# A change to a kernel

A Trainium2 kernel in Tile for eight cores. Each change is traced through the code before it is run; then its result is given, and at the end why.

## The inputs

From the reference program:

~~~python
kernel_name = 'mk_metaformer_d1_conv_nchw256_r2_97c587'
~~~

The reference program's inputs, by name, type and shape, before any split over the cores:

~~~text
x: bfloat16 [8, 128, 32, 32]
L0_conv_wq: bfloat16 [256, 128, 1, 1]
L0_conv_wk: bfloat16 [256, 128, 3, 3]
L0_conv_wv: bfloat16 [256, 128, 3, 3]
L0_conv_mix: bfloat16 [8, 8]
L0_conv_wo: bfloat16 [256, 256, 1, 1]
L0_conv_bo: bfloat16 [256]
L0_ffn_Wr: bfloat16 [128, 8]
L0_ffn_br: bfloat16 [8]
L0_ffn_ln_g: bfloat16 [8, 128]
L0_ffn_ln_b: bfloat16 [8, 128]
L0_ffn_W1: bfloat16 [8, 128, 512]
L0_ffn_b1: bfloat16 [8, 512]
L0_ffn_W2: bfloat16 [8, 512, 128]
L0_ffn_b2: bfloat16 [8, 128]
~~~

## The kernel

This version passes the check below.

~~~python
import numpy as np
from concourse import bass, mybir
F32 = mybir.dt.float32
BF16 = mybir.dt.bfloat16
ACT = mybir.ActivationFunctionType
ALU = mybir.AluOpType
AX = mybir.AxisListType
C, H, W, N = 128, 32, 32, 1024
HEADS, DH = 8, 32
SCALE = DH ** -0.5
E_EXP, HID = 8, 512
BC = 24.0
BMAX = 36.0
def input_shard_spec():
    return {"x": (("core_a", "core_b", "hbm"), None, None, None)}
def _tables():
    half = C // 2
    inv = 1.0 / 10000.0 ** (np.arange(0, half, 2, dtype=np.float32) / half)
    hs = np.linspace(-1.0, 1.0, H).astype(np.float32)
    sh = hs[:, None] * inv[None, :]
    pw = np.broadcast_to(sh.T[:, None, :], (C // 4, H, W))
    ph = np.broadcast_to(sh.T[:, :, None], (C // 4, H, W))
    s = np.concatenate([pw, ph], 0)
    sinu = 2.0 * np.concatenate([np.sin(s), np.cos(s)], 0).reshape(C, N)
    seq = np.linspace(-1.0, 1.0, H)[:, None]
    scales = np.logspace(0.0, np.log(5.0) / np.log(2.0), DH // 4, base=2.0)
    fr = seq * scales[None, :] * np.pi
    xs = np.broadcast_to(fr[:, None, :], (H, H, DH // 4))
    ys = np.broadcast_to(fr[None, :, :], (H, H, DH // 4))
    sin = np.concatenate([np.sin(xs), np.sin(ys)], -1).reshape(N, DH // 2)
    cos = np.concatenate([np.cos(xs), np.cos(ys)], -1).reshape(N, DH // 2)
    sin = np.tile(np.repeat(sin, 2, -1).T, (4, 1))
    cos = np.tile(np.repeat(cos, 2, -1).T, (4, 1))
    ident = np.eye(128)
    rot = np.zeros((128, 128))
    for i in range(0, 128, 2):
        rot[i + 1, i] = -1.0
        rot[i, i + 1] = 1.0
    blk = np.zeros((128, 4))
    for h in range(4):
        blk[h * 32:(h + 1) * 32, h] = 1.0
    import ml_dtypes
    bf = ml_dtypes.bfloat16
    iota = np.tile(np.arange(8), (128, 1))
    cen = ident - 1.0 / 128.0
    small = np.concatenate([ident, rot, cen, blk], 1).astype(bf)
    fl = np.concatenate([ident, iota], 1).astype(np.float32)
    return sinu.astype(bf), np.concatenate([cos, sin], 1).astype(bf), small, fl
def kernel(tc, ins, outs):
    nc = tc.nc
    out = outs[0]
    sinu_np, cs_np, small_np, fl_np = _tables()
    sinu_d = nc.inline_tensor(sinu_np, name="tab_sinu")
    cs_d = nc.inline_tensor(cs_np, name="tab_cs")
    small_d = nc.inline_tensor(small_np, name="tab_small")
    fl_d = nc.inline_tensor(fl_np, name="tab_fl")
    import contextlib
    PE = mybir.EngineType.PE
    with contextlib.ExitStack() as st:
        cp = st.enter_context(tc.sbuf_pool(name="const", bufs=1))
        wp = st.enter_context(tc.sbuf_pool(name="work", bufs=2))
        ep = st.enter_context(tc.sbuf_pool(name="epool", bufs=32))
        pst = st.enter_context(contextlib.ExitStack())
        pp = pst.enter_context(tc.sbuf_pool(name="pro", bufs=1))
        st.enter_context(tc.manual_schedule(engines={PE}))
        cur = {"stacks": [], "n": 0}
        def pools(*specs):
            es = contextlib.ExitStack()
            cur["stacks"].append(es)
            cur["n"] += 1
            for tag, b in specs:
                cur[tag] = es.enter_context(tc.psum_pool(name=f"ps{cur['n']}_{tag}", bufs=b, reuse_waits="tile"))
        def pool_pop():
            cur["stacks"].pop().close()
        def pt(tag, shape, dt=F32, name=None):
            return cur[tag].tile(shape, dt, name=name or tag, tag=tag)
        def psm(shape, dt=F32, name="ms"):
            return pt("ms", shape, dt, name)
        pools(("ms", 8))
        def mm(o, l, r, start, stop, **kw):
            nc.tensor.matmul(o, lhsT=l, rhs=r, start=start, stop=stop, **kw)
        ones128 = cp.tile([128, 128], BF16, name="ones128")
        nc.vector.memset(ones128[:], 1.0 / 128.0)
        dummy = cp.tile([128, 512], BF16, name="dummy")
        nc.vector.memset(dummy[:], 0.0)
        epsc = cp.tile([128, 1], F32, name="epsc")
        nc.vector.memset(epsc[:], 1e-6)
        x_sb = cp.tile([128, N], BF16, name="x_sb")
        x_d = ins["x"][0].rearrange("c h w -> c (h w)")
        nc.sync.dma_start(out=x_sb[:, 0:512], in_=x_d[:, 0:512])
        nc.scalar.dma_start(out=x_sb[:, 512:1024], in_=x_d[:, 512:1024])
        nc.scalar.preload_act_table_set("natural_log_exp_and_others")
        small = cp.tile([128, 388], BF16, name="small")
        nc.sync.dma_start(out=small[:], in_=small_d[:, :])
        ident, rot, cen, blk = small[:, 0:128], small[:, 128:256], small[:, 256:384], small[:, 384:388]
        wk_sb = pp.tile([128, 2, 128, 9], BF16, name="wk_sb")
        wv_sb = pp.tile([128, 2, 128, 9], BF16, name="wv_sb")
        wk_d = ins["L0_conv_wk"].rearrange("(t o) c a b -> t o c (a b)", o=128)
        wv_d = ins["L0_conv_wv"].rearrange("(t o) c a b -> t o c (a b)", o=128)
        nc.sync.dma_start(out=wv_sb[:, 0], in_=wv_d[0])
        nc.sync.dma_start(out=wv_sb[:, 1], in_=wv_d[1])
        sinu = pp.tile([128, N], BF16, name="sinu")
        nc.sync.dma_start(out=sinu[:], in_=sinu_d[:, :])
        nc.sync.dma_start(out=wk_sb[:, 0], in_=wk_d[0])
        wq_sb = pp.tile([128, 2, 128], BF16, name="wq_sb")
        nc.sync.dma_start(out=wq_sb[:], in_=ins["L0_conv_wq"].rearrange("(t o) c a b -> o t (c a b)", o=128))
        cs = pp.tile([128, 2, N], BF16, name="cs")
        nc.sync.dma_start(out=cs[:], in_=cs_d.rearrange("p (t n) -> p t n", t=2))
        cosT, sinT = cs[:, 0], cs[:, 1]
        nc.sync.dma_start(out=wk_sb[:, 1], in_=wk_d[1])
        mixb = cp.tile([128, 64], BF16, name="mixb")
        nc.gpsimd.dma_start(out=mixb[:], in_=ins["L0_conv_mix"].rearrange("(o h) g -> o (h g)", o=1).to_broadcast([128, 64]))
        fl = cp.tile([128, 136], F32, name="fl")
        nc.sync.dma_start(out=fl[:], in_=fl_d[:, :])
        identf, iota8 = fl[:, 0:128], fl[:, 128:136]
        wo_sb = cp.tile([128, 2, 256], BF16, name="wo_sb")
        nc.sync.dma_start(out=wo_sb[:], in_=ins["L0_conv_wo"].rearrange("(t o) c a b -> o t (c a b)", o=128))
        w1_sb = cp.tile([128, 8, HID], BF16, name="w1_sb")
        nc.sync.dma_start(out=w1_sb[:], in_=ins["L0_ffn_W1"].rearrange("e d h -> d e h"))
        lg_sb = cp.tile([8, 128], BF16, name="lg_sb")
        nc.sync.dma_start(out=lg_sb[:], in_=ins["L0_ffn_ln_g"][:, :])
        lb_sb = cp.tile([8, 128], BF16, name="lb_sb")
        nc.sync.dma_start(out=lb_sb[:], in_=ins["L0_ffn_ln_b"][:, :])
        b1_sb = cp.tile([32, 128], BF16, name="b1_sb")
        nc.sync.dma_start(out=b1_sb[:], in_=ins["L0_ffn_b1"].rearrange("e (c p) -> (e c) p", p=128))
        b2_sb = cp.tile([8, 128], BF16, name="b2_sb")
        nc.sync.dma_start(out=b2_sb[:], in_=ins["L0_ffn_b2"][:, :])
        bo_sb = cp.tile([1, 256], BF16, name="bo_sb")
        nc.sync.dma_start(out=bo_sb[:], in_=ins["L0_conv_bo"].rearrange("(o n) -> o n", o=1))
        br_sb = cp.tile([128, 8], BF16, name="br_sb")
        nc.gpsimd.dma_start(out=br_sb[:], in_=ins["L0_ffn_br"].rearrange("(o n) -> o n", o=1).to_broadcast([128, 8]))
        wr_sb = cp.tile([128, 8], BF16, name="wr_sb")
        nc.sync.dma_start(out=wr_sb[:], in_=ins["L0_ffn_Wr"][:, :])
        w2_sb = cp.tile([128, 8, 4, 128], BF16, name="w2_sb")
        nc.sync.dma_start(out=w2_sb[:], in_=ins["L0_ffn_W2"].rearrange("e (c p) d -> p e c d", p=128))
        pads = [cp.tile([128, 34, 32], BF16, name=f"pad{d}") for d in range(3)]
        for d in range(3):
            nc.gpsimd.memset(pads[d][:], 0.0)
        ones1 = cp.tile([1, 128], BF16, name="ones1")
        nc.gpsimd.memset(ones1[:], 1.0)
        ones4 = cp.tile([4, 128], F32, name="ones4")
        nc.gpsimd.memset(ones4[:], SCALE * SCALE)
        neghalf = cp.tile([128, 4], F32, name="neghalf")
        nc.gpsimd.memset(neghalf[:], -0.5)
        wrf = cp.tile([128, 8], F32, name="wrf")
        nc.gpsimd.tensor_copy(out=wrf[:], in_=wr_sb[:])
        Vp = [cp.tile([128, 8, 258], BF16, name=f"Vp{j}") for j in range(8)]
        for jt in range(8):
            nc.gpsimd.memset(Vp[jt][:, :, 256:258], 1.0)
        mixrep = cp.tile([128, 64, 32], BF16, name="mixrep")
        vsb = cp.tile([128, 8, 256], BF16, name="vsb")
        nc.gpsimd.tensor_copy(out=mixrep[:], in_=mixb[:].unsqueeze(2).to_broadcast([128, 64, 32]))
        def warm(n, cols=512):
            w = psm([128, 512], name="warm")
            for _ in range(n):
                mm(w[:, 0:cols], ones128[:], dummy[:, 0:cols], True, True)
        wkT = pp.tile([128, 2, 9, 128], BF16, name="wkT")
        wvT = pp.tile([128, 9, 256], BF16, name="wvT")
        wqT = pp.tile([128, 2, 128], BF16, name="wqT")
        def evac(eng, o, i):
            if eng == 0:
                nc.vector.tensor_copy(out=o, in_=i)
            else:
                nc.scalar.copy(out=o, in_=i)
        def trans_wk(t, e, gs=(0, 1)):
            for g in gs:
                a, b = ((0, 5), (5, 9))[g]
                p = psm([128, b - a, 128], BF16)
                for tap in range(a, b):
                    nc.tensor.transpose(p[:, tap - a], wk_sb[:, t, :, tap], ident)
                evac(e[g], wkT[:, t, a:b], p[:])
        def trans_wv(t, e):
            for g, (a, b) in enumerate(((0, 5), (5, 9))):
                p = psm([128, b - a, 128], BF16)
                for tap in range(a, b):
                    nc.tensor.transpose(p[:, tap - a], wv_sb[:, t, :, tap], ident)
                evac(e[g], wvT[:, a:b, t * 128:(t + 1) * 128], p[:])
        xc = pp.tile([128, N], BF16, name="xc")
        sq = pp.tile([128, N], BF16, name="sq")
        rstd = pp.tile([128, N], BF16, name="rstd")
        lnv = pp.tile([128, N], F32, name="lnv")
        xn = pp.tile([128, N], BF16, name="xn")
        mps = {}
        def ln_mm(i):
            mps[i] = psm([128, 512])
            mm(mps[i][:], cen, x_sb[:, i * 512:(i + 1) * 512], True, True)
        def ln_mean(i):
            s = slice(i * 512, (i + 1) * 512)
            p = mps[i]
            nc.scalar.activation(out=sq[:, s], in_=p[:], func=ACT.Square)
            nc.vector.tensor_copy(out=xc[:, s], in_=p[:])
        def ln_var(i):
            s = slice(i * 512, (i + 1) * 512)
            r = slice(1 + 16 * i, 17 + 16 * i)
            p = psm([128, 512])
            mm(p[:], ones128[:], sq[:, s], True, True)
            nc.scalar.activation(out=lnv[:, s], in_=p[:], func=ACT.Ln, bias=epsc[:])
            nc.scalar.activation(out=rstd[:, s], in_=lnv[:, s], func=ACT.Exp, scale=-0.5)
            nc.vector.tensor_tensor(out=xn[:, s], in0=xc[:, s], in1=rstd[:, s], op=ALU.mult)
            nc.vector.tensor_tensor(
                out=pads[1][:, r, :], in0=xn[:, s].rearrange("p (h w) -> p h w", w=32),
                in1=sinu[:, s].rearrange("p (h w) -> p h w", w=32), op=ALU.add)
            nc.vector.tensor_copy(out=pads[0][:, r, 1:32], in_=pads[1][:, r, 0:31])
            evac(i, pads[2][:, r, 0:31], pads[1][:, r, 1:32])
        q_all = cp.tile([128, 2 * N], BF16, name="q_all")
        k_all = cp.tile([128, 2 * N], BF16, name="k_all")
        qr = [q_all[:, t * N:(t + 1) * N] for t in range(2)]
        kr = [k_all[:, t * N:(t + 1) * N] for t in range(2)]
        negB = [cp.tile([128, 1], F32, name=f"negB{t}") for t in range(2)]
        raw, rc, rs, sqq = {}, {}, {}, {}
        def conv_q(t, i, e):
            p = psm([128, 512])
            mm(p[:], wqT[:, t], pads[1][:, 1 + 16 * i:17 + 16 * i, :], True, True)
            rope_pre(t, 0, i, p, e)
        def conv_k(t, i, e):
            p = psm([128, 512])
            for tap in range(9):
                dy, dx = tap // 3, tap % 3
                mm(p[:], wkT[:, t, tap], pads[dx][:, dy + 16 * i:dy + 16 * i + 16, :], tap == 0, tap == 8)
            rope_pre(t, 1, i, p, e)
        def rope_pre(t, w, i, p, e):
            s = slice(i * 512, (i + 1) * 512)
            k = (t, w, i)
            raw[k] = pp.tile([128, 512], BF16, name="raw", bufs=2)
            rc[k] = pp.tile([128, 512], BF16, name="rc", bufs=3)
            rs[k] = pp.tile([128, 512], BF16, name="rs", bufs=3)
            sqq[k] = pp.tile([128, 512], BF16, name="sqq", bufs=4)
            evac(e, raw[k][:], p[:])
            nc.vector.tensor_tensor(out=rc[k][:], in0=raw[k][:], in1=cosT[:, s], op=ALU.mult)
            nc.vector.tensor_tensor(out=rs[k][:], in0=raw[k][:], in1=sinT[:, s], op=ALU.mult)
            nc.vector.tensor_tensor(out=sqq[k][:], in0=raw[k][:], in1=raw[k][:], op=ALU.mult)
        def rope_mm(t, w, i, e):
            s = slice(i * 512, (i + 1) * 512)
            k = (t, w, i)
            p = psm([128, 512])
            mm(p[:], ident, rc[k][:], True, False)
            mm(p[:], rot, rs[k][:], False, True)
            evac(e, (qr, kr)[w][t][:, s], p[:])
        nrm, mxs = {}, {}
        def norms(t):
            n_ps = psm([128, 2, 8, 4])
            for w in range(2):
                for i in range(8):
                    mm(n_ps[:, w, i], sqq[t, w, i // 4][:, (i % 4) * 128:(i % 4 + 1) * 128], blk, True, True, skip_group_check=True)
            mx = wp.tile([128, 2, 4], F32, name="mx")
            nc.vector.tensor_reduce(out=mx[:], in_=n_ps[:].rearrange("p w i h -> p w h i"), op=ALU.max, axis=AX.X)
            mxs[t] = mx
        def bound1(t):
            mt = psm([4, 2, 128])
            for w in range(2):
                nc.tensor.transpose(mt[:, w], mxs[t][:, w], identf)
            m2 = wp.tile([4, 2], F32, name="m2")
            nc.vector.tensor_reduce(out=m2[:], in_=mt[:], op=ALU.max, axis=AX.X)
            pr = wp.tile([4, 1], F32, name="pr")
            nc.vector.tensor_tensor(out=pr[:], in0=m2[:, 0:1], in1=m2[:, 1:2], op=ALU.mult)
            mxs[t] = pr
        def bound2(t):
            bp = psm([128, 1])
            mm(bp[:], ones4[:], mxs[t][:], True, True)
            nc.vector.tensor_scalar(out=negB[t][:], in0=bp[:], scalar1=-0.5 / BC, scalar2=-0.5 * BC, op0=ALU.mult, op1=ALU.add)
        Et = {}
        def dots(half, t, jt):
            dp = [pt("pd", [128, 2, 512]) for _ in range(2)]
            for r in range(4):
                mm(dp[r // 2][:, r % 2], kr[t][32 * r:32 * r + 32, jt * 128:(jt + 1) * 128],
                   qr[t][32 * r:32 * r + 32, half * 512:(half + 1) * 512], True, True, tile_position=(32 * r, 0))
            for g in range(2):
                e = ep.tile([128, 2, 512], BF16, name="E")
                nc.scalar.activation(out=e[:], in_=dp[g][:], func=ACT.Exp, scale=SCALE, bias=negB[t][:])
                Et[half, t, jt, g] = e
        vhold = {}
        def vconv(jt, tag="av", part=None):
            if part != 1:
                vhold[jt] = pt(tag, [128, 256])
            vps = vhold[jt]
            for tap in range(*((0, 9), (0, 5), (5, 9))[0 if part is None else part + 1]):
                dy, dx = tap // 3, tap % 3
                mm(vps[:], pads[dx][:, dy + 4 * jt:dy + 4 * jt + 4, :].rearrange("p h w -> p (h w)"), wvT[:, tap], tap == 0, tap == 8)
            if part != 0:
                nc.vector.tensor_copy(out=vsb[:, jt], in_=vps[:])
                vscale(jt, 0, nc.vector)
                vscale(jt, 1, nc.gpsimd)
        def vscale(jt, t, eng):
            eng.tensor_tensor(
                out=Vp[jt][:, 4 * t:4 * t + 4, 0:256], in0=vsb[:, jt].unsqueeze(1).to_broadcast([128, 4, 256]),
                in1=mixrep[:, 32 * t:32 * t + 32].rearrange("p (h g) d -> p h (g d)", h=4), op=ALU.mult)
        acc = cp.tile([128, 4, 256], F32, name="acc")
        accb = cp.tile([128, 16, 256], BF16, name="accb")
        def chain(half, t, i4, r):
            it = half * 4 + i4
            h = t * 4 + r
            o = pt("av", [128, 257])
            for jt in range(8):
                mm(o[:], Et[half, t, jt, r // 2][:, r % 2, i4 * 128:(i4 + 1) * 128], Vp[jt][:, h, 0:257], jt == 0, jt == 7)
            rec = wp.tile([128, 1], F32, name="rec")
            nc.vector.reciprocal(out=rec[:], in_=o[:, 256:257])
            if h == 0:
                nc.vector.tensor_scalar(out=acc[:, i4], in0=o[:, 0:256], scalar1=rec[:], scalar2=None, op0=ALU.mult)
            else:
                dst = accb[:, it] if h == 7 else acc[:, i4]
                nc.vector.scalar_tensor_tensor(out=dst, in0=o[:, 0:256], scalar=rec[:], in1=acc[:, i4], op0=ALU.mult, op1=ALU.add)
        def chains(half, t):
            return [(lambda i4=i4, r=r: chain(half, t, i4, r)) for i4 in range(4) for r in range(4)]
        blkf = cp.tile([128, 4], F32, name="blkf")
        nc.gpsimd.tensor_copy(out=blkf[:], in_=blk)
        flag_f = cp.tile([128, 1], F32, name="flag_f")
        flag_i = cp.tile([128, 1], mybir.dt.int32, name="flag_i")
        def make_flag():
            nc.vector.tensor_tensor(out=flag_f[:], in0=negB[0][:], in1=negB[1][:], op=ALU.min)
            nc.vector.tensor_scalar(out=flag_f[:], in0=flag_f[:], scalar1=-BMAX, scalar2=None, op0=ALU.is_lt)
            nc.vector.tensor_copy(out=flag_i[:], in_=flag_f[:])
        def fallback(facc, it, t):
            for r in range(4):
                qm = lp.tile([128, 2, 128], BF16, name="xnn")
                nc.vector.tensor_scalar(out=qm[:, 0], in0=q_all[:, bass.ds(t * 1024 + it * 128, 128)], scalar1=blkf[:, r:r + 1], scalar2=None, op0=ALU.mult)
                d = pt("pd", [128, 2, 512])
                for jh in range(2):
                    mm(d[:, jh], qm[:, 0], k_all[:, bass.ds(t * 1024 + jh * 512, 512)], True, True)
                nm = lp.tile([128, 1], F32, name="fnm")
                nc.vector.tensor_reduce(out=nm[:], in_=d[:].rearrange("p a b -> p (a b)"), op=ALU.max, axis=AX.X)
                nc.vector.tensor_scalar(out=nm[:], in0=nm[:], scalar1=-SCALE, scalar2=None, op0=ALU.mult)
                ee = lp.tile([128, 4, 256], BF16, name="hT", bufs=3)
                e = ee[:].rearrange("p c (j n) -> p (c j) n", n=128)
                ef = lp.tile([128, 4, 256], BF16, name="hT", bufs=3)
                eT = ef[:].rearrange("p c (j n) -> p (c j) n", n=128)
                nc.scalar.activation(out=ee[:].rearrange("p a b -> p (a b)"), in_=d[:].rearrange("p a b -> p (a b)"), func=ACT.Exp, scale=SCALE, bias=nm[:])
                p = psm([128, 8, 128], BF16)
                for jt in range(8):
                    nc.tensor.transpose(p[:, jt], e[:, jt], ident)
                nc.vector.tensor_copy(out=eT, in_=p[:])
                o = pt("av", [128, 257])
                for jt in range(8):
                    mm(o[:], eT[:, jt], Vp[jt][:, bass.ds(t * 4 + r, 1), 0:257].rearrange("p a d -> p (a d)"), jt == 0, jt == 7)
                rec = lp.tile([128, 1], F32, name="frec")
                nc.vector.reciprocal(out=rec[:], in_=o[:, 256:257])
                nc.vector.scalar_tensor_tensor(out=facc, in0=o[:, 0:256], scalar=rec[:], in1=facc, op0=ALU.mult, op1=ALU.add)
        woT = cp.tile([128, 2, 256], BF16, name="woT")
        lgT = cp.tile([128, 8], F32, name="lgT")
        lbT = cp.tile([128, 8], BF16, name="lbT")
        b1T = cp.tile([128, 32], F32, name="b1T")
        b1r = cp.tile([128, 32], F32, name="b1r")
        xT = cp.tile([128, 8, 128], BF16, name="xT")
        def prep1():
            p = psm([128, 2, 2, 128], BF16)
            for k in range(2):
                for t in range(2):
                    nc.tensor.transpose(p[:, k, t], wo_sb[:, t, k * 128:(k + 1) * 128], ident)
            nc.vector.tensor_copy(out=woT[:], in_=p[:].rearrange("p k t o -> p k (t o)"))
        def prep0():
            p = psm([128, 8, 128], BF16)
            for i in range(8):
                nc.tensor.transpose(p[:, i], x_sb[:, i * 128:(i + 1) * 128], ident)
            nc.vector.tensor_copy(out=xT[:], in_=p[:])
        def prep2():
            p = psm([128, 48], BF16)
            nc.tensor.transpose(p[:, 0:8], lg_sb[:], ident[0:8, 0:8])
            nc.tensor.transpose(p[:, 8:16], lb_sb[:], ident[0:8, 0:8])
            nc.tensor.transpose(p[:, 16:48], b1_sb[:], ident[0:32, 0:32])
            nc.vector.tensor_copy(out=lgT[:], in_=p[:, 0:8])
            nc.vector.tensor_copy(out=lbT[:], in_=p[:, 8:16])
            nc.vector.tensor_copy(out=b1r[:], in_=p[:, 16:48])
        def prep3():
            p = psm([128, 32])
            for e in range(8):
                for c in range(4):
                    mm(p[:, e * 4 + c:e * 4 + c + 1], w1_sb[:, e, c * 128:(c + 1) * 128], lbT[:, e:e + 1], True, True, skip_group_check=True)
            nc.vector.tensor_tensor(out=b1T[:], in0=p[:], in1=b1r[:], op=ALU.add)
            for e in range(8):
                nc.gpsimd.tensor_scalar(out=w1_sb[:, e], in0=w1_sb[:, e], scalar1=lgT[:, e:e + 1], scalar2=1.0, op0=ALU.mult, op1=ALU.mult)
        warm(8)
        ln_mm(0)
        ln_mm(1)
        with tc.high_priority():
            ln_mean(0)
        ln_mean(1)
        prep0()
        with tc.high_priority():
            ln_var(0)
        trans_wv(0, (0, 0))
        ln_var(1)
        trans_wv(1, (0, 0))
        trans_wk(0, (0, 0))
        p = psm([128, 2, 128], BF16)
        for t in range(2):
            nc.tensor.transpose(p[:, t], wq_sb[:, t], ident)
        nc.scalar.copy(out=wqT[:], in_=p[:])
        vconv(0, "ms")
        conv_k(0, 0, 1)
        conv_q(0, 0, 1)
        conv_k(0, 1, 1)
        conv_q(0, 1, 1)
        rope_mm(0, 1, 0, 1)
        rope_mm(0, 0, 0, 1)
        vconv(1, "ms")
        rope_mm(0, 1, 1, 1)
        norms(0)
        rope_mm(0, 0, 1, 1)
        trans_wk(1, (1, 1), (0,))
        bound1(0)
        trans_wk(1, (1, 1), (1,))
        bound2(0)
        pool_pop()
        pools(("av", 2), ("ms", 2))
        pools(("pd", 2))
        dots(0, 0, 0)
        conv_k(1, 0, 0)
        dots(0, 0, 1)
        vconv(2)
        conv_q(1, 0, 0)
        dots(0, 0, 2)
        conv_k(1, 1, 0)
        dots(0, 0, 3)
        vconv(3)
        conv_q(1, 1, 0)
        rope_mm(1, 1, 0, 0)
        dots(0, 0, 4)
        vconv(4)
        rope_mm(1, 0, 0, 0)
        rope_mm(1, 1, 1, 0)
        dots(0, 0, 5)
        vconv(5)
        rope_mm(1, 0, 1, 0)
        norms(1)
        prep1()
        dots(0, 0, 6)
        vconv(6, "av")
        prep2()
        bound1(1)
        dots(0, 0, 7)
        vconv(7, "av")
        bound2(1)
        make_flag()
        prep3()
        pst.close()
        cp2 = st.enter_context(tc.sbuf_pool(name="late", bufs=1, reuse_waits="tile"))
        lp = st.enter_context(tc.sbuf_pool(name="late2", bufs=2, reuse_waits="tile"))
        t_res = cp2.tile([128, 8, 128], F32, name="t_res")
        xnT = cp2.tile([128, 8, 128], BF16, name="xnT")
        gates = cp2.tile([128, 8, 8], F32, name="gates")
        yacc = cp2.tile([128, 8, 128], F32, name="yacc")
        ybf = cp2.tile([128, 8, 128], BF16, name="ybf")
        yT = cp2.tile([128, N], BF16, name="yT")
        keep = {}
        def t1(half, sub):
            p = psm([128, 2, 2, 128], BF16)
            for i4 in range(2):
                for k in range(2):
                    nc.tensor.transpose(p[:, i4, k], accb[:, bass.ds(flag * 8 + (half * 4 + 2 * sub + i4), 1), k * 128:(k + 1) * 128].rearrange("p a d -> p (a d)"), ident)
            oT = lp.tile([128, 2, 2, 128], BF16, name="oT")
            nc.vector.tensor_copy(out=oT[:], in_=p[:])
            keep["oT", sub] = oT
        def t2(half, sub):
            oT = keep["oT", sub]
            o = psm([128, 2, 256])
            for i4 in range(2):
                mm(o[:, i4], ones1[:], bo_sb[:], True, False)
                for k in range(2):
                    mm(o[:, i4], oT[:, i4, k], woT[:, k], False, k == 1)
            th = lp.tile([128, 2, 128], F32, name="th")
            nc.scalar.activation(out=th[:], in_=o[:, :, 128:256], func=ACT.Tanh, scale=0.5)
            hs = slice(half * 4 + 2 * sub, half * 4 + 2 * sub + 2)
            nc.vector.scalar_tensor_tensor(out=th[:], in0=th[:], scalar=1.0, in1=o[:, :, 0:128], op0=ALU.add, op1=ALU.mult)
            nc.vector.scalar_tensor_tensor(out=t_res[:, hs], in0=th[:], scalar=0.5, in1=xT[:, hs], op0=ALU.mult, op1=ALU.add)
            mv = lp.tile([128, 2, 2], F32, name="mv")
            for i4 in range(2):
                bs = lp.tile([128, 6], F32, name="bs")
                nc.vector.bn_stats(out=bs[:], in_=t_res[:, half * 4 + 2 * sub + i4])
                nc.vector.bn_aggr(out=mv[:, i4], in_=bs[:])
            ve = lp.tile([128, 2, 2], F32, name="ve")
            nc.gpsimd.tensor_scalar(out=ve[:, 1], in0=mv[:, :, 1], scalar1=1.0 + 1e-5, scalar2=1e-10, op0=ALU.mult, op1=ALU.add)
            nc.gpsimd.tensor_scalar(out=ve[:, 0], in0=mv[:, :, 1], scalar1=1.0, scalar2=1e-5, op0=ALU.mult, op1=ALU.add)
            rsd = lp.tile([128, 2, 2], F32, name="rsd")
            nc.gpsimd.tensor_tensor(out=rsd[:], in0=ve[:], in1=neghalf[:].rearrange("p (a b) -> p a b", a=2), op=ALU.pow)
            xnn = lp.tile([128, 2, 128], BF16, name="xnn")
            xt = lp.tile([128, 2, 128], F32, name="xt")
            for i4 in range(2):
                tt = t_res[:, half * 4 + 2 * sub + i4]
                nc.vector.tensor_scalar(out=xnn[:, i4], in0=tt, scalar1=mv[:, i4, 0:1], scalar2=rsd[:, 1, i4:i4 + 1], op0=ALU.subtract, op1=ALU.mult)
            for i4 in range(2):
                tt = t_res[:, half * 4 + 2 * sub + i4]
                nc.vector.tensor_scalar(out=xt[:, i4], in0=tt, scalar1=mv[:, i4, 0:1], scalar2=rsd[:, 0, i4:i4 + 1], op0=ALU.subtract, op1=ALU.mult)
            keep["xnn", sub], keep["xt", sub] = xnn, xt
        def t3(half, sub):
            p = psm([128, 2, 128], BF16)
            for i4 in range(2):
                nc.tensor.transpose(p[:, i4], keep["xnn", sub][:, i4], ident)
            nc.vector.tensor_copy(out=xnT[:, half * 4 + 2 * sub:half * 4 + 2 * sub + 2], in_=p[:])
            p = psm([128, 2, 128])
            for i4 in range(2):
                nc.tensor.transpose(p[:, i4], keep["xt", sub][:, i4], identf)
            xtT = lp.tile([128, 2, 128], F32, name="xtT")
            nc.vector.tensor_copy(out=xtT[:], in_=p[:])
            keep["xtT", sub] = xtT
        def t4(half, sub):
            hs = slice(half * 4 + 2 * sub, half * 4 + 2 * sub + 2)
            lg = psm([128, 2, 8])
            for i4 in range(2):
                mm(lg[:, i4], keep["xtT", sub][:, i4], wrf[:], True, True, skip_group_check=True)
            l = lp.tile([128, 2, 8], F32, name="l")
            nc.vector.tensor_tensor(out=l[:], in0=lg[:], in1=br_sb[:].unsqueeze(1).to_broadcast([128, 2, 8]), op=ALU.add)
            top = lp.tile([128, 2, 8], F32, name="top")
            idx = lp.tile([128, 2, 8], mybir.dt.uint32, name="idx")
            idf = lp.tile([128, 2, 8], F32, name="idf")
            for i4 in range(2):
                nc.vector.max(out=top[:, i4], in_=l[:, i4])
                nc.vector.max_index(idx[:, i4], top[:, i4], l[:, i4])
            nc.vector.tensor_copy(out=idf[:], in_=idx[:])
            g = lp.tile([128, 2, 2], F32, name="g")
            nc.vector.tensor_tensor(out=g[:, 1], in0=top[:, :, 0], in1=top[:, :, 1], op=ALU.subtract)
            nc.scalar.activation(out=g[:, 0], in_=g[:, 1], func=ACT.Tanh, scale=0.5)
            nc.vector.tensor_scalar(out=g[:, 1], in0=g[:, 0], scalar1=-0.5, scalar2=0.5, op0=ALU.mult, op1=ALU.add)
            nc.vector.tensor_scalar(out=g[:, 0], in0=g[:, 0], scalar1=0.5, scalar2=0.5, op0=ALU.mult, op1=ALU.add)
            eq = lp.tile([128, 2, 2, 8], F32, name="eq")
            io = iota8.unsqueeze(1).to_broadcast([128, 2, 8])
            for j in range(2):
                nc.vector.tensor_tensor(out=eq[:, j], in0=io, in1=idf[:, :, j:j + 1].to_broadcast([128, 2, 8]), op=ALU.is_equal)
                nc.vector.tensor_tensor(out=eq[:, j], in0=eq[:, j], in1=g[:, j].unsqueeze(2).to_broadcast([128, 2, 8]), op=ALU.mult)
            nc.vector.tensor_tensor(out=gates[:, hs], in0=eq[:, 0], in1=eq[:, 1], op=ALU.add)
        def t5(half, sub):
            p = psm([8, 2, 128])
            for i4 in range(2):
                nc.tensor.transpose(p[:, i4], gates[:, half * 4 + 2 * sub + i4], identf)
            gT = lp.tile([8, 2, 128], BF16, name="gT")
            nc.vector.tensor_copy(out=gT[:], in_=p[:])
            keep["gT", sub] = gT
        def t6(half, sub):
            hs = slice(half * 4 + 2 * sub, half * 4 + 2 * sub + 2)
            p = psm([128, 2, 128])
            for i4 in range(2):
                mm(p[:, i4], keep["gT", sub][:, i4], b2_sb[:], True, True)
            nc.vector.tensor_tensor(out=yacc[:, hs], in0=t_res[:, hs], in1=p[:], op=ALU.add)
        hTs = {}
        ytags = ["y"]
        def ffn1(i0, n, e, q):
            w = n * 128
            if n == 4:
                hT = ep.tile([128, 2, 512], BF16, name="E")
            else:
                if q == 0:
                    if i0 == 4 and e < 3:
                        hTs[i0, e, 2] = lp.tile([128, 4, w], BF16, name="hT", bufs=3)
                    else:
                        hTs[i0, e, 2] = ep.tile([128, 4, w], BF16, name="E")
                hT = hTs[i0, e, 2][:, 2 * q:2 * q + 2]
            hTs[i0, e, q] = hT
            rhs = xnT[:, i0:i0 + n].rearrange("p i n -> p (i n)")
            if n == 4:
                for j in range(2):
                    hp = pt("hp", [128, 512])
                    c = 2 * q + j
                    mm(hp[:], w1_sb[:, e, c * 128:(c + 1) * 128], rhs, True, True)
                    nc.scalar.activation(out=hT[:, j], in_=hp[:], func=ACT.Gelu, bias=b1T[:, e * 4 + c:e * 4 + c + 1])
            else:
                hp = pt("hp", [128, 2, w])
                for j in range(2):
                    c = 2 * q + j
                    mm(hp[:, j], w1_sb[:, e, c * 128:(c + 1) * 128], rhs, True, True)
                for j in range(2):
                    c = 2 * q + j
                    nc.scalar.activation(out=hT[:, j], in_=hp[:, j], func=ACT.Gelu, bias=b1T[:, e * 4 + c:e * 4 + c + 1])
        def ffn2(i0, n, e, q):
            ytags.append(ytags.pop(0))
            y = pt(ytags[0], [128, 2, 128])
            for j in range(2):
                k = 2 * q + j
                for c in range(4):
                    mm(y[:, j], hTs[i0, e, c // 2][:, c % 2, k * 128:(k + 1) * 128], w2_sb[:, e, c], c == 0, c == 3)
            for j in range(2):
                it = i0 + 2 * q + j
                dst = ybf if e == 7 else yacc
                nc.vector.scalar_tensor_tensor(out=dst[:, it], in0=y[:, j], scalar=gates[:, it, e:e + 1], in1=yacc[:, it], op0=ALU.mult, op1=ALU.add)
        def units(f, i0, n, qs):
            return [(lambda e=e, q=q: f(i0, n, e, q)) for e in range(8) for q in range(qs)]
        o_d = out.rearrange("b c h w -> c b (h w)")
        def finish(i0, n):
            p = psm([128, n, 128], BF16)
            for i in range(n):
                nc.tensor.transpose(p[:, i], ybf[:, i0 + i], ident)
            s = slice(i0 * 128, (i0 + n) * 128)
            nc.vector.tensor_copy(out=yT[:, s], in_=p[:].rearrange("p i n -> p (i n)"))
            every = lp.tile([128, 8, n * 128], BF16, name="every", tag=f"every{n}", bufs=2 if n == 1 else 1)
            with tc.collective(replica_groups=[list(range(8))], shared_outs=[every[:]], sems=1) as cc:
                (recv,) = cc.sems
                cc.remote_dma_broadcast_einops(every[:], yT[:, s], remote_sem=recv, repeat="R p f -> S p R f")
                cc.wait_inc(recv, 16, acquire=[every[:]])
            nc.sync.dma_start(out=o_d[:, :, s], in_=every[:])
        def phase(half, t, nxt, tl):
            d = 0
            for i, f in enumerate(chains(half, t)):
                if i % 2 == 0 and d < 8:
                    dots(*nxt, d)
                    d += 1
                f()
                for fn, sub in tl.get(i, ()):
                    fn(0, sub)
        phase(0, 0, (0, 1), {})
        flag = nc.values_load(flag_i[0:1, 0:1], min_val=0, max_val=1)
        with tc.If(flag > 0, preferred_fallthrough_block=False):
            with tc.For_i(0, 8) as it:
                facc = acc[:, 0]
                nc.vector.memset(facc, 0.0)
                with tc.For_i(0, 2) as t:
                    fallback(facc, it, t)
                nc.vector.tensor_copy(out=accb[:, bass.ds(it + 8, 1), :].rearrange("p a d -> p (a d)"), in_=facc)
        phase(0, 1, (1, 0), {8: [(t1, 0)], 9: [(t2, 0)], 15: [(t3, 0)]})
        phase(1, 0, (1, 1), {0: [(t4, 0)], 1: [(t1, 1)], 2: [(t2, 1)], 3: [(t5, 0)], 5: [(t6, 0)], 9: [(t3, 1)], 10: [(t4, 1)], 13: [(t5, 1)], 14: [(t6, 1)]})
        pool_pop()
        pools(("hp", 2), ("y", 2))
        A1, A2 = units(ffn1, 0, 4, 2), units(ffn2, 0, 4, 2)
        B1, B2 = units(ffn1, 4, 2, 2), units(ffn2, 4, 2, 1)
        C1, C2 = units(ffn1, 6, 2, 2), units(ffn2, 6, 2, 1)
        def take(u, n=1):
            for _ in range(n):
                if u:
                    u.pop(0)()
        sched = {8: [t1], 9: [t2], 13: [t3], 14: [t4]}
        for i, f in enumerate(chains(1, 1)):
            with tc.high_priority() if i == 15 else contextlib.nullcontext():
                f()
            take(A1)
            if i >= 4 and i % 2 == 0:
                take(A2)
            for fn in sched.get(i, ()):
                fn(1, 0)
            if i >= 14:
                take(B1, 2)
        ytags.append("av")
        take(A2)
        with tc.high_priority():
            t1(1, 1)
        take(A2)
        with tc.high_priority():
            t2(1, 1)
        for k in range(5):
            take(B1, 2)
            if k == 0:
                t5(1, 0)
            if k == 1:
                t6(1, 0)
            take(A2, 2)
        with tc.high_priority():
            t3(1, 1)
        take(B1, 2)
        t4(1, 1)
        take(A2, 10)
        take(C1, 2)
        take(B2, 2)
        finish(0, 4)
        t5(1, 1)
        take(C1, 2)
        take(B2, 2)
        t6(1, 1)
        take(C1, 2)
        take(B2, 2)
        take(C1, 2)
        take(B2, 2)
        take(C1, 2)
        take(C2, 1)
        finish(4, 2)
        take(C2, 1)
        take(C1, 2)
        take(C2, 2)
        take(C1, 2)
        take(C2, 2)
        take(C1, 2)
        take(C2, 2)
        finish(6, 1)
        finish(7, 1)
        pool_pop()
        pool_pop()
~~~

## The check

Each version is built for the chip and then run in the instruction-level simulator with its race detector on. The run must end, and the outputs must be finite and agree with the reference within bounds. A version can fail by a data race, a semaphore race, a deadlock, NaN or inf, wrong values, a read of memory that it has not written, or a refusal by the build. The simulator fills memory that was never written with NaN and refuses most reads of bytes that still belong to an earlier tile. Tile gives a tile its slot at its first write; tiles of one tag take their slots in the order in which the code first writes them, while other ready work may be reordered; a deadlock over slots is found when the kernel is built. The race detector takes semaphore waits and drains, with what follows from them, as order. Queue order serves between TensorE's matmuls and transposes, except in the row-tile case below; on another engine it does not order a compute instruction's write after an earlier compute instruction's read, whatever the distance. It also counts as data races, when nothing orders them, two engines on one PSUM bank and 32-partition quadrant, reads included; two matmuls from different row tiles of one tiling mode into one bank and quadrant; and two Pool instructions in which different Q7 cores both read or both write the same 16 partitions, the cores being counted from each operand's start partition. A wait on an engine's compute instruction covers its earlier compute instructions. Most reads of SBUF or PSUM bytes last written under another tensor's name are refused, padding included.

## Change 1, to the kernel above

~~~diff
--- before.py
+++ after.py
@@ -169,12 +169,12 @@
                 for tap in range(a, b):
                     nc.tensor.transpose(p[:, tap - a], wk_sb[:, t, :, tap], ident)
                 evac(e[g], wkT[:, t, a:b], p[:])
-        def trans_wv(t, e):
-            for g, (a, b) in enumerate(((0, 5), (5, 9))):
-                p = psm([128, b - a, 128], BF16)
-                for tap in range(a, b):
-                    nc.tensor.transpose(p[:, tap - a], wv_sb[:, t, :, tap], ident)
-                evac(e[g], wvT[:, a:b, t * 128:(t + 1) * 128], p[:])
+        def trans_wv(t, g, e):
+            a, b = ((0, 5), (5, 9))[g]
+            p = psm([128, b - a, 128], BF16)
+            for tap in range(a, b):
+                nc.tensor.transpose(p[:, tap - a], wv_sb[:, t, :, tap], ident)
+            evac(e, wvT[:, a:b, t * 128:(t + 1) * 128], p[:])
         xc = pp.tile([128, N], BF16, name="xc")
         sq = pp.tile([128, N], BF16, name="sq")
         rstd = pp.tile([128, N], BF16, name="rstd")
@@ -334,6 +334,7 @@
                 rec = lp.tile([128, 1], F32, name="frec")
                 nc.vector.reciprocal(out=rec[:], in_=o[:, 256:257])
                 nc.vector.scalar_tensor_tensor(out=facc, in0=o[:, 0:256], scalar=rec[:], in1=facc, op0=ALU.mult, op1=ALU.add)
+        keep = {}
         woT = cp.tile([128, 2, 256], BF16, name="woT")
         lgT = cp.tile([128, 8], F32, name="lgT")
         lbT = cp.tile([128, 8], BF16, name="lbT")
@@ -347,10 +348,11 @@
                     nc.tensor.transpose(p[:, k, t], wo_sb[:, t, k * 128:(k + 1) * 128], ident)
             nc.vector.tensor_copy(out=woT[:], in_=p[:].rearrange("p k t o -> p k (t o)"))
         def prep0():
-            p = psm([128, 8, 128], BF16)
+            keep["xT"] = psm([128, 8, 128], BF16)
             for i in range(8):
-                nc.tensor.transpose(p[:, i], x_sb[:, i * 128:(i + 1) * 128], ident)
-            nc.vector.tensor_copy(out=xT[:], in_=p[:])
+                nc.tensor.transpose(keep["xT"][:, i], x_sb[:, i * 128:(i + 1) * 128], ident)
+        def prep0b():
+            nc.vector.tensor_copy(out=xT[:], in_=keep["xT"][:])
         def prep2():
             p = psm([128, 48], BF16)
             nc.tensor.transpose(p[:, 0:8], lg_sb[:], ident[0:8, 0:8])
@@ -374,11 +376,13 @@
             ln_mean(0)
         ln_mean(1)
         prep0()
+        trans_wv(0, 0, 0)
         with tc.high_priority():
             ln_var(0)
-        trans_wv(0, (0, 0))
+        trans_wv(1, 0, 0)
         ln_var(1)
-        trans_wv(1, (0, 0))
+        trans_wv(0, 1, 1)
+        trans_wv(1, 1, 0)
         trans_wk(0, (0, 0))
         p = psm([128, 2, 128], BF16)
         for t in range(2):
@@ -386,6 +390,7 @@
         nc.scalar.copy(out=wqT[:], in_=p[:])
         vconv(0, "ms")
         conv_k(0, 0, 1)
+        prep0b()
         conv_q(0, 0, 1)
         conv_k(0, 1, 1)
         conv_q(0, 1, 1)
@@ -393,25 +398,28 @@
         rope_mm(0, 0, 0, 1)
         vconv(1, "ms")
         rope_mm(0, 1, 1, 1)
-        norms(0)
+        with tc.high_priority():
+            norms(0)
         rope_mm(0, 0, 1, 1)
-        trans_wk(1, (1, 1), (0,))
-        bound1(0)
-        trans_wk(1, (1, 1), (1,))
-        bound2(0)
         pool_pop()
         pools(("av", 2), ("ms", 2))
         pools(("pd", 2))
+        trans_wk(1, (1, 1), (0,))
+        with tc.high_priority():
+            bound1(0)
+        trans_wk(1, (1, 1), (1,))
         dots(0, 0, 0)
+        with tc.high_priority():
+            bound2(0)
         conv_k(1, 0, 0)
         dots(0, 0, 1)
         vconv(2)
-        conv_q(1, 0, 0)
+        conv_q(1, 0, 1)
         dots(0, 0, 2)
         conv_k(1, 1, 0)
         dots(0, 0, 3)
         vconv(3)
-        conv_q(1, 1, 0)
+        conv_q(1, 1, 1)
         rope_mm(1, 1, 0, 0)
         dots(0, 0, 4)
         vconv(4)
@@ -419,7 +427,7 @@
         rope_mm(1, 1, 1, 0)
         dots(0, 0, 5)
         vconv(5)
-        rope_mm(1, 0, 1, 0)
+        rope_mm(1, 0, 1, 1)
         norms(1)
         prep1()
         dots(0, 0, 6)
@@ -440,7 +448,6 @@
         yacc = cp2.tile([128, 8, 128], F32, name="yacc")
         ybf = cp2.tile([128, 8, 128], BF16, name="ybf")
         yT = cp2.tile([128, N], BF16, name="yT")
-        keep = {}
         def t1(half, sub):
             p = psm([128, 2, 2, 128], BF16)
             for i4 in range(2):
~~~

### Trace

**Step 1. The hunks in order.**
- `trans_wv(t, g, e)`: one call now makes one `ms` PSUM tile and fills either taps 0-4 or 5-8 of `wvT`. `e` becomes a scalar.
- `keep = {}` moves up, ahead of the `prep` functions. The later definition is removed.
- `prep0` stores its `ms` tile in `keep["xT"]`. `prep0b` does the copy to `xT`.
- Prologue order: four single `trans_wv` calls are interleaved with `ln_var`. `prep0b()` comes after `conv_k(0, 0, 1)`.
- `norms(0)` is put under `high_priority`. `trans_wk(1, ...)`, `bound1(0)` and `bound2(0)` move behind the pool switch, so their tiles come from `ms` with 2 slots. `dots(0, 0, 0)` is now called before `bound2(0)`.
- `conv_q(1, 0, ·)`, `conv_q(1, 1, ·)` and `rope_mm(1, 0, 1, ·)` evacuate on ScalarE instead of VectorE.

**Step 2. Does every byte of `wvT` still get written?** The calls are (0,0,0), (1,0,0), (0,1,1), (1,1,0). With `a, b = ((0, 5), (5, 9))[g]` they cover:
- t=0 taps 0-4, columns 0-127;
- t=1 taps 0-4, columns 128-255;
- t=0 taps 5-8, columns 0-127;
- t=1 taps 5-8, columns 128-255.

All 9 taps by 256 columns are covered before `vconv(0, "ms")` reads `wvT[:, tap]`. In `evac(e, ...)` the scalar e=1 selects `nc.scalar.copy`, a PSUM read into SBUF, which ScalarE may do. A tile holds 5 × 128 × 2 = 1280 bytes, which fits a 2 KiB bank. This hunk is complete.

**Step 3. Does holding `keep["xT"]` starve the 8 `ms` slots?** The tile is 8 × 128 × 2 = 2048 bytes, exactly one bank. Before `prep0b` the code opens these further `ms` tiles: wv00, ln_var(0), wv10, ln_var(1), wv01, wv11, two of `trans_wk(0)`, the wq tile, `vconv(0)` and `conv_k(0,0)`. That is 11. One of them may need the slot that the xT tile holds.

The release needs `nc.vector.tensor_copy(out=xT[:], in_=keep["xT"][:])`. That VectorE copy depends only on the eight transposes in `prep0`, which come earlier on TensorE. Only TensorE is under `manual_schedule(engines={PE})`, so the copy can be taken as ready work while a later transpose waits for a slot. No circle forms through it. The tile's last access also comes before `pool_pop()`.

**Step 4. Is `keep` always bound?** `prep0` and `prep0b` use `keep["xT"]` after the new `keep = {}`. `t1` to `t6` use other keys of the same dict, such as `("oT", sub)`. The key "xT" is a string while `("xt", sub)` is a tuple, so nothing collides.

**Step 5. Are the moved blocks legal in the new pools?** `trans_wk(1, (1, 1), (0,))` takes one `ms` tile. `bound1(0)` takes `mt`, [4, 2, 128] fp32, 1024 bytes. `trans_wk(1, (1, 1), (1,))` takes one more, and `bound2(0)` takes `bp`. Each is evacuated by VectorE or ScalarE without needing a later tile, so two slots can turn over. Banks: `av` 2, `ms` 2, and `pd` 2 × 4096 bytes = 4 banks, 8 in total.

`norms(0)` stays in the first pool; its result `mx` is in SBUF, so `bound1` can read `mxs[0]` after the switch. `wkT[:, 1]` taps 0-8 are written before `conv_k(1, 0, 0)`.

**Step 6. Who writes `negB[0]` before `dots(0, 0, 0)` reads it?** The read is in `dots`: `nc.scalar.activation(out=e[:], in_=dp[g][:], func=ACT.Exp, scale=SCALE, bias=negB[t][:])`, with t=0, for g=0 and g=1. The only write is in `bound2`: `nc.vector.tensor_scalar(out=negB[t][:], in0=bp[:], ...)`. No memset touches `negB`; its creation is `negB = [cp.tile([128, 1], F32, name=f"negB{t}") for t in range(2)]`, which writes nothing.

The calls now run:
- `trans_wk(1, (1, 1), (1,))`;
- `dots(0, 0, 0)`, where both activations read `negB0`, with no earlier write;
- `bound2(0)` under `high_priority`, the first write of `negB0`.

Before the change the order was `bound2(0)`, the pool switch, `dots(0, 0, 0)`.

**Step 7. Could `tc.high_priority()` lift `bound2` in front of those reads?** Dependencies are recorded instruction by instruction as the code is traced. When the activation is traced there is no earlier writer of `negB0`, so it gets no read-after-write edge. When the `tensor_scalar` of `bound2` is traced, the earlier readers give it a write-after-read edge. Priority chooses among ready instructions and cannot remove that edge, so the write is held behind both activations. TensorE is in code order too: the four `dots` matmuls precede the `ones4` matmul of `bound2`.

The first Exp therefore takes a bias from [128, 1] bytes that nothing has written, on every schedule. Since a tile gets its slot at its first write, `negB0` does not even have a slot when this read is met.

**Step 8. What follows downstream.** If the read were let through, the fill is NaN, so `Et[0, 0, 0, 0]` and `Et[0, 0, 0, 1]` would be all NaN. `chain(0, 0, i4, r)` uses jt=0 in every accumulation, so `acc` would be NaN for half 0. That is a consequence of the unwritten read. `dots(0, 0, 1)` onward come after `bound2(0)` and are correct, and `negB[1]` is written by `bound2(1)` before `phase(0, 0, (0, 1), {})` reads it.

**Step 9. The remaining engine switches.** `conv_q(1, i, 1)` and `rope_mm(1, 0, 1, 1)` evacuate fp32 PSUM to bf16 SBUF by `nc.scalar.copy`. The Trainium skill's PSUM page allows ScalarE to read PSUM. The `raw`, `rc`, `rs` and `sqq` rotations are unchanged in order.

**Step 10. Weighing.** The slot question of step 3 closes on the independent copy, and the moved transposes find their slots. The certain fault is step 6: `bias=negB[t][:]` in `dots(0, 0, 0)` is traced before the only write of `negB0`. NaN in the outputs would be its later effect, and a build refusal a less likely form of it. The forecast is a read of memory that was never written.

Verdict before the run: it reads memory that it has not written, or goes out of bounds (chance of passing: 3 in 100).

### Result

The version read memory that it had not written, or went out of bounds.

~~~text
concourse.bass_interp.WorkerFailure: Worker process crashed during simulation: 1 (exit code 1), 2 (exit code 1), 3 (exit code 1), 4 (exit code 1), 5 (exit code 1), 6 (exit code 1), 7 (exit code 1), 8 (exit code 1)
Worker 1 raised RuntimeError: Attempt to read data for sbuf tensor negB0_202 (id: 55) accessed memory that's uninitialized
(The other workers' errors are in this exception's `raised`, and on stderr.)
~~~

## Trying a fix

Step 6 found this fault: `negB0_202` in the message is `negB[0]`, read as the Exp bias by `dots(0, 0, 0)` ahead of `bound2(0)`. The repair must write it first; swapping the two calls does so and keeps both in the new pools.

~~~diff
--- before.py
+++ after.py
@@ -409,7 +409,7 @@
             bound1(0)
         trans_wk(1, (1, 1), (1,))
+        with tc.high_priority():
+            bound2(0)
         dots(0, 0, 0)
-        with tc.high_priority():
-            bound2(0)
         conv_k(1, 0, 0)
         dots(0, 0, 1)
~~~

With `bound2(0)` traced first, both activations of `dots(0, 0, 0)` depend on its write of `negB0`. The `bp` tile takes one of two `ms` slots, freed by the copies of `trans_wk` or the reduction of `bound1`, none of which needs a later tile. The held xT tile is released by a copy that depends only on earlier transposes. The remaining risk is a second fault hidden by the first, such as a slot deadlock; it weighs little. Chance of passing: 90 in 100.

The patched version passed the check.

The run confirms that writing `negB0` first is enough and that the other hunks pass with it; it tested none of them alone, and the patched version was not run on a chip. The patch cures the fault. It takes back one reordering of change 1: on TensorE, in code order, the four matmuls of `dots(0, 0, 0)`, which need no bias, now stand behind the `ones4` matmul. By the code, `bound2(0)` could also stand before `trans_wk(1, (1, 1), (1,))`; that was not run.

## Why change 1 failed

The rule comes from the check, which refuses this read of unwritten memory, and from the order of the calls: outside a loop, a write traced after a read cannot supply it, whatever its priority. Before change 1, `bound2(0)` stood ahead of `pool_pop()` and `dots(0, 0, 0)`, which protected the read.

A chip would likely be harmed (not run): jt=0 would be exponentiated with leftover bytes as bias, while jt=1 to 7 use the real bound, so the softmax shift would no longer cancel in `chain`.

The trace in hindsight. The forecast was right, and by the true cause; steps 6 and 7 decided it and hold. Recounted: 11 `ms` tiles between `prep0` and `prep0b`, 2048 bytes for the xT tile, 1024 for `mt`, and 2 + 2 + 4 = 8 banks all hold.

The result settles that the build accepted the unwritten read, which step 10 had left as a less likely refusal. Step 7's remark that `negB0` has no slot yet is not settled by the message, and the NaN spread of step 8 was not run.

The patched version keeps `prep0b`, the pool switch and the engine switches as change 1 wrote them, and it passes. That bears out the closings of steps 3, 5 and 9 for the hunks together, with `bound2(0)` and `dots(0, 0, 0)` exchanged.

To carry over. When a change moves a producer call past a consumer call, or raises its priority, find the first traced write of every operand the consumer reads, bias and scale included; priority does not create a read-after-write edge.
